# A change to a kernel

A Trainium2 kernel in raw Bass. Each change is traced through the code before it is run; then its result is given, and at the end why.

## The inputs

From the reference program:

~~~python
kernel_name = 'mk_gnn_resnorm_d4_gnn_r8_8b0f88'
~~~

The reference program's inputs, by name, type and shape:

~~~text
x: float32 [12500, 32]
src: int32 [212500]
dst: int32 [212500]
edge_attr_3: float32 [212500, 3]
L0_gnn_W1: float32 [32, 64]
L0_gnn_b1: float32 [64]
L0_gnn_W2: float32 [64, 64]
L0_gnn_b2: float32 [64]
L0_gnn_W3: float32 [64, 64]
L0_gnn_b3: float32 [64]
L0_gnn_W4: float32 [64, 32]
L0_gnn_b4: float32 [32]
L2_gnn_W1: float32 [64, 32, 32]
L2_gnn_R1: float32 [32, 32]
L2_gnn_b1: float32 [32]
L2_gnn_g1: float32 [32]
L2_gnn_be1: float32 [32]
L2_gnn_W2: float32 [64, 32, 32]
L2_gnn_R2: float32 [32, 32]
L2_gnn_b2: float32 [32]
L2_gnn_g2: float32 [32]
L2_gnn_be2: float32 [32]
L2_gnn_W3: float32 [64, 32, 32]
L2_gnn_R3: float32 [32, 32]
L2_gnn_b3: float32 [32]
L2_gnn_g3: float32 [32]
L2_gnn_be3: float32 [32]
L3_gnn_w: float32 [4, 32, 32]
L3_gnn_fc_w: float32 [1, 64]
L3_gnn_fc_b: float32 [1]
L3_gnn_bias: float32 [32]
~~~

## The kernel

This version passes the check below. Parts that the changes do not touch are left out, as marked.

~~~python
from contextlib import ExitStack
import concourse.bass as bass
from concourse import mybir
F32 = mybir.dt.float32
BF16 = mybir.dt.bfloat16
F16 = mybir.dt.float16
I32 = mybir.dt.int32
ALU = mybir.AluOpType
ACT = mybir.ActivationFunctionType
AX = mybir.AxisListType
P = 128
N = 12500
# ... lines 13 to 18 left out
G = 16
TW = 12
GW = 144
SUB = 4
SUBS = G // SUB
AHEAD = 8
BASIS_AT = (0, 2, 4, 6)
ET = 1664
RING = 4
TURNS = ET // (RING * G)
HALVES = RING * TURNS
WIN = P
# ... lines 31 to 36 left out
LINEAR = ["gin1", "gin2", "gcn1", "gcn2"]
LW = 12
DT = 832
DENSE = {"gin1": 416, "gin2": 640, "gcn1": DT, "gcn2": DT}
UNIT = {"gin1": 32, "gin2": 40, "gcn1": 32, "gcn2": 32}
NEAR_TURNS = {"gin1": 13, "gin2": 8, "gcn1": 13, "gcn2": 13}
# ... lines 43 to 46 left out
OCT = 8
HIS = 11
NCH = 9
CODES = NCH * HIS * LW
GROUP = NCH * HIS * LW * OCT
# ... lines 52 to 70 left out
def near_halves(p):
    return (ET - DENSE.get(p, 0)) // G
class Signal:
    WAY = ["close"]
    def __init__(self, sem, plan, lead=0, wide=None):
        self.sem, self.lead = sem, lead
        self.plans = {"close": plan, "wide": plan if wide is None else wide}
        self.bases = {}
        for way, events in self.plans.items():
            n, self.bases[way] = 0, {}
            for phase in events:
                self.bases[way][phase] = n
                n += events[phase]
    @property
    def plan(self):
        return self.plans[self.WAY[0]]
    def events(self, phase):
        return self.plan[phase]
    def done(self, phase, k):
        return k + (self.bases[self.WAY[0]][phase] + self.lead + 1)
def build(nc, x, src_tile, dst_tile, dst_base, half_base, src_row, dst_ext, attr_tile, gW1, gb1, gW2, gb2, gW3, gb3,
          gW4, gb4, sW, sR, sb_, sg, sbe, aw, fc_w, fc_b, abias, out):
    ctx = ExitStack()
    with ctx:
        def sb(name, shape, dt=F32):
            return ctx.enter_context(nc.sbuf_tensor(name, shape, dt))
        def sem(name):
            return ctx.enter_context(nc.semaphore(name))
# ... lines 99 to 108 left out
        ROW["gin2"], ROW["collect"] = HID, L3ROW
        PASSES = ["gin1", "gin2", "gcn1", "gcn2", "sp1", "sp2", "sp3", "collect", "apply"]
        SPLINE = ["sp1", "sp2", "sp3"]
        big = sb("big", [P, SCAL * ET])
        acc = big[:, 0:NP + WIN]
        rowch = big[:, :].rearrange("p (c e) -> p c e", c=SCAL)
        nodes = sb("nodes", [P, SCAL * ET])
        yn = nodes[:, 0:NT * C].rearrange("p (t c) -> p t c", c=C)
        rn = nodes[:, NT * C:2 * NT * C].rearrange("p (t c) -> p t c", c=C)
        tb_at = SCAL * ET - NT * HID
        tb_h = nodes[:, tb_at:tb_at + NT * HID].rearrange("p (t c) -> p t c", c=HID)
        tb = nodes[:, tb_at:tb_at + NT * C].rearrange("p (t c) -> p t c", c=C)
        tb_att = nodes[:, tb_at:tb_at + NT * L3ROW].rearrange("p (t c) -> p t c", c=L3ROW)
        tilech = nodes[:, :].rearrange("p (c t) -> p c t", c=SCAL)
        all_src = nodes[:, (SCAL - 1) * ET:].bitcast(I32)
        all_attr = nodes[:, (SCAL - 4) * ET:(SCAL - 1) * ET]
        xn = sb("xn", [P, NT, C])
        xc_flat = sb("xc", [P, NT * C])
        xc = xc_flat[:, :].rearrange("p (t c) -> p t c", c=C)
        loc = sb("loc", [P, ET + G])
        firsts_of = sb("firsts_of", [33, ET], I32)
        base = firsts_of[0:1, :]
        offs = firsts_of[32:33, :]
        code = xc_flat[:, 0:DT]
        src_lo = xc_flat[:, DT:2 * DT]
        src_i = xc_flat[:, 2 * DT:3 * DT].bitcast(I32)
        low = xc_flat[:, 0:NT * HID // 2].bitcast(BF16).rearrange("p (t c) -> p t c", c=HID)
        staged_counts = nodes[:, 0:GROUP].bitcast(BF16).rearrange("p (s n) -> p s n", s=2)
        code_i = nodes[:, 0:CODES].bitcast(I32)
        src_hi = nodes[:, CODES:CODES + DT]
        x_left = nodes[:, 0:NT * C].rearrange("p (t c) -> p t c", c=C)
        code_at = GROUP
        code_oh = nodes[:, code_at:code_at + 2 * CODES].bitcast(BF16).rearrange("p (s n) -> p s n", s=4)
        code_at += 2 * CODES
        lo_oh = nodes[:, code_at:code_at + SUB * P].bitcast(BF16).rearrange("p (s t n) -> p s t n", s=2, n=P)
        code_at += SUB * P
        code_iota = nodes[:, code_at:code_at + CODES // 2].bitcast(F16)
        def piece(p, r):
            n = UNIT[p] // OCT * (GROUP // NCH)
# ... lines 148 to 190 left out
        oh_near2 = carve(2 * G * LW).rearrange("p (h t j) -> p h t j", h=2, j=LW)
# ... lines 192 to 196 left out
        oh_near1 = carve(2 * G * LW).rearrange("p (h t j) -> p h t j", h=2, j=LW)
# ... lines 198 to 261 left out
        abr = sb("abr", [P, C])
        idx = sb("idx", [P, RING, G], I32)
        car = sb("car", [P, SCAL])
        pen8 = sb("pen8", [P, SCAL])
        carr = sb("carr", [SCAL, P])
        penr = sb("penr", [SCAL, P])
        carry = sb("carry", [SCAL, P + 1])
        init = sb("init", [P, SCAL])
        ps = ctx.enter_context(nc.psum_tensor("ps", [P, 8, 512], F32))
        oh_close = ps[:, 6, 0:2 * G * TW].rearrange("p (h t j) -> p h t j", h=2, j=TW)
        places = ps[:, 7, 0:GW]
        weights = ps[:, 0:HEADS, 0:MOST]
        near_basis = ps[:, 7, 0:2 * G * KS].rearrange("p (h t k) -> p h t k", h=2, k=KS)
        halves, subs = HALVES, HALVES * SUBS
        AGGREGATES = [p for p in PASSES if p != "collect"]
        near_subs = {p: near_halves(p) * SUBS for p in LINEAR}
        every = {p: subs for p in AGGREGATES}
        made_u = {p: subs for p in SPLINE + ["apply"]}
        chunked = sum(SIZES) // G
# ... lines 281 to 287 stand in the diff
        ut_ready = Signal(sem("ut_ready"), {}, lead=2, wide={p: subs for p in SPLINE})
        z_ready = Signal(sem("z_ready"), {}, lead=4, wide={p: 2 * subs for p in SPLINE})
        y_ready = Signal(sem("y_ready"), {}, lead=4 * SUBS, wide={p: 2 * subs for p in SPLINE})
        msg_ready = Signal(sem("msg_ready"), {}, wide={p: 2 * subs for p in SPLINE})
        v_ready = Signal(sem("v_ready"), {p: ET for p in SPLINE}, lead=2 * G, wide={})
        mom_ps = Signal(sem("mom_ps"), {p: ET for p in SPLINE}, lead=8, wide={})
        mom_added = Signal(sem("mom_added"), {p: ET for p in SPLINE}, lead=8, wide={})
        mom_zero = Signal(sem("mom_zero"), {p: halves + 2 for p in SPLINE}, wide={})
        agg_ps = Signal(sem("agg_ps"), {p: halves + 1 for p in SPLINE}, lead=2, wide={})
        agg_added = Signal(sem("agg_added"), {**{p: halves + 1 for p in SPLINE}, "apply": chunked}, lead=2, wide={})
        lo_made = Signal(sem("lo_made"), {"gin1": DT // SUB}, wide={})
        code_made = Signal(sem("code_made"), {"gin1": DT}, wide={})
        built = Signal(sem("built"), {"gin1": DT}, lead=4, wide={})
        evicted = Signal(sem("evicted"), {"gin1": DT}, lead=2, wide={})
        units = {p: DENSE[p] // UNIT[p] for p in UNIT}
        adds = {p: UNIT[p] for p in UNIT}
        piece_used = Signal(sem("piece_used"), {p: units[p] * NCH for p in UNIT}, lead=3, wide={})
        unit_added = Signal(sem("unit_added"), {p: units[p] * adds[p] for p in UNIT}, lead=2 * max(adds.values()), wide={})
# ... lines 306 to 321 left out
        scal_copied = Signal(sem("scal_copied"), {"collect": halves}, lead=RING)
# ... lines 323 to 329 left out
        bas_ready = Signal(sem("bas_ready"), {}, lead=2, wide={"gin1": halves})
# ... lines 331 to 346 left out
        NODE = ["gin1", "gin2", "gcn1", "gcn2", "sp1", "sp2", "sp3", "apply"]
        HIDDEN = ["gin1", "gin2"]
        hid_ps = Signal(sem("hid_ps"), {p: BLOCKS for p in HIDDEN})
        hid_ready = Signal(sem("hid_ready"), {p: BLOCKS for p in HIDDEN}, lead=2)
        fm_ps = Signal(sem("fm_ps"), {"gin1": BLOCKS})
        out_ps = Signal(sem("out_ps"), {p: BLOCKS for p in NODE}, lead=2)
        out_done = Signal(sem("out_done"), {p: BLOCKS for p in NODE}, lead=4)
        fm_done = Signal(sem("fm_done"), {"gin1": BLOCKS}, lead=1)
# ... lines 355 to 357 left out
        turned_ps = Signal(sem("turned_ps"), {p: BLOCKS for p in TURNED}, lead=2)
        turned = Signal(sem("turned"), {p: BLOCKS for p in TURNED}, lead=2)
        proj_ps = Signal(sem("proj_ps"), {p: BLOCKS for p in PROJ}, lead=2)
        proj_done = Signal(sem("proj_done"), {p: BLOCKS for p in PROJ}, lead=2)
# ... lines 362 to 365 left out
        cstaged = Signal(sem("cstaged"), {}, wide={"rows": SCAL, "tiles": HEADS})
        cturn_ps = Signal(sem("cturn_ps"), {}, lead=2, wide={"rows": SCAL, "tiles": HEADS})
        cturned = Signal(sem("cturned"), {}, lead=1, wide={"rows": SCAL, "tiles": HEADS})
        LEADS = {"pe": [sums_ready, ut_ps, z_ready, mom_ps, agg_ps, out_ps, turned_ps, proj_ps, cturn_ps],
                 "dve": [added, u_ready, y_ready, v_ready, mom_added, agg_added, bas_ready, out_done, proj_done,
# ... lines 371 to 373 left out
        def lead_in(eng, name):
            for s in LEADS[name]:
                eng.sem_inc(s.sem, s.lead)
# ... lines 377 to 389 left out
        def ring_uses(p, close, r):
            n = 0
            for q in PASSES[:PASSES.index(p)]:
                ring = ring_of(q, close)
                n += (near_halves(q) if close else halves) // ring if r < ring else 0
# ... lines 395 to 400 left out
        def gin1_subs(o):
            return [divmod(m, SUBS) for m in range(3 * o, 3 * o + 3)]
        def gin1_chunk(o, x, first):
            if first:
                c = 3 * (o - (STEPS - 3)) + x
            elif o == 0:
                c = 0 if x == 1 else NCH
            else:
                c = 2 * o - 1 + x if x < 2 else NCH
            return c if 0 <= c < NCH else None
        def gin1_loads(o, b, first):
            place = {(max(o, 1), 3): [2 * o + 1], (o, 6): [2 * o + 2]}
            if first:
                place = {(4, 3): [0, 1], (5, 3): [2], (5, 6): [3], (6, 0): [4], (6, 3): [5], (6, 6): [6], (7, 0): [7],
                         (7, 3): [8]}
            return [c for c in place.get((o, b), []) if c < NCH]
# ... lines 417 to 424 stand in the diff
            hpt = near_halves(p) // NEAR_TURNS[p]
            steps, left = [], [(j, s) for j in range(hpt) for s in range(SUBS)]
            for c in range(UPT * NCH):
                upto = (c + 1) * hpt * SUBS // (UPT * NCH)
                steps.append((divmod(c, NCH), [left.pop(0) for _ in range(upto - (hpt * SUBS - len(left)))]))
            return hpt, steps
        def hold(eng, name, s, value):
            eng.wait_ge(s, value)
            if name == "pool":
                eng.sem_inc(asked_pool, 1)
        def quarter_landed(eng, name, p, r, s, uses):
            hold(eng, name, quarter_in[r][s], uses * (16 * SUB) + 16 * SUB * TURNS * SPLINE.index(p))
        def half_landed(eng, name, p, r, uses):
            if p in SPLINE:
                for s in range(SUBS):
                    quarter_landed(eng, name, p, r, s, uses)
            else:
                hold(eng, name, gathered[p][r], uses * (16 * G))
        def rows(p, r):
            w = {"gin1": C + 4, "apply": L3ROW}.get(p) or ROW[p]
            return work[:, r * G * w:(r + 1) * G * w].rearrange("p (t c) -> p t c", c=w)
        def one_hot_rows(p):
            return oh if p in SPLINE or p == "apply" else oh_rows
        def acc_rows(p):
            return {"gin1": C + 1, "gin2": HID, "apply": P}.get(p, C)
        def flat(bank, n, rows_=P):
            return ps[0:rows_, bank:bank + -(-n // 512), :].rearrange("p b n -> p (b n)")[:, 0:n]
# ... lines 452 to 473 left out
        def _(sp):
# ... lines 475 to 485 left out
            def index_loads(p, close=True):
                near, ring = close and p in UNIT, ring_of(p, close)
                turns, hpt = (NEAR_TURNS[p], near_halves(p) // NEAR_TURNS[p]) if near else (TURNS, RING)
                first = DENSE[p] if near else 0
                if near and p == "gin1":
                    def load_idx(i, j):
                        r, use = j % ring, (hpt // ring) * i + j // ring
                        if not (isinstance(use, int) and use == 0):
                            sp.wait_ge(gathered[p][r], use * (16 * G))
                        sp.dma_start(idx[:, r, :],
                                     src_tile[:, bass.ds((hpt * i + j) * G + first, G)]).then_inc(idx_in[r], 16)
                    for j in range(ring):
                        load_idx(0, j)
                    with sp.Fori(0, turns - 1) as i:
                        for j in range(hpt):
                            load_idx(i, j + ring)
                    for j in range(hpt - ring):
                        load_idx(turns - 1, j + ring)
                    return
                with sp.Fori(0, turns) as i:
                    for j in range(hpt):
                        k, r, h = hpt * i + j, j % ring, j % 2
                        tile0 = k * G + first
                        use = (hpt // ring) * i + j // ring
                        if p != "apply":
# ... lines 511 to 520 left out
                        if p == "apply":
                            sp.wait_ge(u_ready.sem, u_ready.done(p, SUBS * (k - 2) + SUBS - 1))
                            sp.dma_start(rows(p, h).rearrange("p t c -> p (t c)"),
# ... lines 524 to 533 left out
            def load_rows(q, j):
                first, n, before = chunk_halves(q)
                k, m = first + j, before + j
                sp.wait_ge(u_ready.sem, u_ready.done("apply", SUBS * (m - 2) + SUBS - 1))
# ... lines 538 to 551 left out
            def rest(close):
# ... lines 553 to 579 left out
                if not close:
# ... lines 581 to 584 left out
                    index_loads("apply", close)
# ... lines 586 to 593 left out
        def _(pool):
# ... lines 595 to 605 left out
            def gathers(p, close=True):
                near, ring = close and p in UNIT, ring_of(p, close)
                turns, hpt = (NEAR_TURNS[p], near_halves(p) // NEAR_TURNS[p]) if near else (TURNS, RING)
                if near and p != "gin1":
                    before = LINEAR[LINEAR.index(p) - 1]
# ... lines 611 to 622 left out
                def half(k, r, use, held):
# ... lines 624 to 628 left out
                    else:
                        hold(pool, "pool", sums_ready.sem, sums_ready.done(p, SUBS * (k - ring) + SUBS - 1))
                    if not held:
                        hold(pool, "pool", idx_in[r], (use + 1) * 16 + 16 * ring_uses(p, close, r))
                    for t in range(G):
                        tile = (DENSE[p] if near else 0) + k * G + t if held else 0
                        place = all_src[:, tile:tile + 1] if held else idx[:, r, t:t + 1]
                        pool.indirect_dma_start(
                            out=rows(p, r)[:, t, 0:ROW[p]], out_offset=None, in_=TABLE[p],
                            in_offset=bass.IndirectOffsetOnAxis(ap=place, axis=0),
                        ).then_inc(quarter_in[r][t // SUB] if p in SPLINE else gathered[p][r], 16)
                if close and p not in ("gin1", "gin2"):
                    hold(pool, "pool", all_src_in, 16)
                    for k in range(near_halves(p) if near else HALVES):
                        half(k, k % ring, k // ring, True)
                    return
                with pool.Fori(0, turns) as i:
                    for j in range(hpt):
                        half(hpt * i + j, j % ring, (hpt // ring) * i + j // ring, False)
# ... lines 648 to 652 left out
        def _(pe):
# ... lines 654 to 659 left out
            def window_sums(p, k, h, s, rhs_row):
                g = SUBS * k + s
                pe.wait_ge(added.sem, added.done(p, SUB * (g - 2) + SUB - 1))
                for q in range(SUB):
                    m = acc_rows(p)
                    last = nc.tensor.matmul(ps[0:m, 6 + s % 2, q * WIN:(q + 1) * WIN], rhs_row(q),
                                            one_hot_rows(p)[:, h, s * SUB + q, :], start=True, stop=True)
                last.then_inc(sums_ready.sem, 1)
# ... lines 668 to 686 left out
            def edge_pass(p):
                with pe.Fori(0, TURNS) as i:
                    for r in range(RING):
                        k, h = RING * i + r, r % 2
                        hold(pe, "pe", onehot_ready.sem, onehot_ready.done(p, k))
                        if p in SPLINE:
                            turns_of_rows(p, k, 0)
                            turns_of_rows(p, k, 1)
                            for s in range(SUBS):
                                kernels_product(p, k, s, 0)
                                kernels_product(p, k, s, 1)
                                if s >= 1:
                                    message_sums(p, k, h, s - 1)
                                    if s + 1 < SUBS:
                                        turns_of_rows(p, k, s + 1)
                            message_sums(p, k, h, SUBS - 1)
                        elif p == "apply":
                            for s in range(SUBS):
                                hold(pe, "pe", u_ready.sem, u_ready.done(p, SUBS * k + s))
                                window_sums(p, k, h, s, lambda q: u0[:, s % 2, q, :])
                        else:
                            hold(pe, "pe", gathered[p][r], (i + 1) * (16 * G))
                            for s in range(SUBS):
# ... lines 710 to 720 stand in the diff
                if b % SUB == 0:
                    hold(pe, "pe", lo_made.sem, lo_made.done("gin1", n // SUB))
                hold(pe, "pe", code_made.sem, code_made.done("gin1", n))
                pe.wait_ge(evicted.sem, evicted.done("gin1", n - 2))
                for q in range(3):
                    w = CODES // 3
                    last = nc.tensor.matmul(ps[:, 3 * (b % 2) + q, 0:w], lo_oh[:, (b // SUB) % 2, b % SUB, :],
                                            code_oh[:, b % 4, q * w:(q + 1) * w], start=True, stop=True)
                last.then_inc(built.sem, 1)
            def piece_product(p, c, r, landed, sides):
                groups = UNIT[p] // OCT
                hold(pe, "pe", piece_in[r], landed * 16)
                for hi in range(HIS):
                    t = c * HIS + hi
                    if t >= NT:
                        continue
                    got = piece(p, r)[:, :, hi * OCT * LW:(hi + 1) * OCT * LW]
                    for part, m, bank, at_ in sides if t < NT - 1 else sides[::-1]:
                        to = ps[0:m, bank, at_:at_ + UNIT[p] * LW].rearrange("p (g n) -> p g n", g=groups)
                        last = nc.tensor.matmul(to, part[:, t, 0:m], got, start=(t == 0 and m == sides[0][1]),
                                                stop=(t == NT - 1 and m == sides[0][1]))
                last.then_inc(piece_used.sem, 1)
            def near_gin1(p):
                hpt = near_halves(p) // NEAR_TURNS[p]
                def dense(unit, c):
                    if c == 0:
                        hold(pe, "pe", unit_added.sem, unit_added.done(p, adds[p] * unit - 1))
                    uses = (NCH + 1) // 2 if c % 2 == 0 else NCH // 2
                    piece_product(p, c, c % 2, unit * uses + (c // 2 + 1), [(parts1, SPLIT1, 7, 0)])
                def turn_(i, first=False):
                    for o in range(STEPS):
                        for x, (j, s) in enumerate(gin1_subs(o)):
                            k, h, r = hpt * i + j, j % 2, j % 3
                            if s == 0:
                                hold(pe, "pe", onehot_ready.sem, onehot_ready.done(p, k))
                                hold(pe, "pe", gathered[p][r], ((hpt // 3) * i + (j // 3 + 1)) * (16 * G))
                            near_sums(p, k, h, s, lambda q: rows(p, r)[:, s * SUB + q, 0:acc_rows(p)])
                            for b in range(3 * x, min(3 * x + 3, OCT)):
                                build_counts(OCT * (STEPS * i + o) + b, b)
                            c = gin1_chunk(o, x, first)
                            if c is not None:
                                dense(i, c)
                pe.wait_ge(parts_ready, 1)
                turn_(0, first=True)
                with pe.Fori(0, NEAR_TURNS[p] // 2) as i:
                    turn_(2 * i + 1)
                    turn_(2 * i + 2)
            def near_pass(p):
                hpt, steps = near_plan(p)
                npr, n_in = PIECES[p], pieces_before(p)
                pe.wait_ge(parts_ready, list(UNIT).index(p) + 1)
                with pe.Fori(0, NEAR_TURNS[p]) as i:
                    for c, ((u, ch), subs_) in enumerate(steps):
                        unit, r = UPT * i + u, c % npr
                        if ch == 0:
                            hold(pe, "pe", unit_added.sem, unit_added.done(p, adds[p] * (unit - 1) - 1))
                        sides = [(high_mid, P, u % 2, 0), (low, HID, u % 2, 0)] if p == "gin2" else [(parts3g, 3 * C, u % 2, 0)]
                        piece_product(p, ch, r, (UPT * NCH // npr) * i + (c // npr + 1 + n_in[r]), sides)
                        for j, s in subs_:
                            k, h, rr = hpt * i + j, j % 2, j % RING
                            if s == 0:
                                hold(pe, "pe", onehot_ready.sem, onehot_ready.done(p, k))
                                hold(pe, "pe", gathered[p][rr], ((hpt // RING) * i + (j // RING + 1)) * (16 * G))
                            near_sums(p, k, h, s, lambda q: rows(p, rr)[:, s * SUB + q, 0:acc_rows(p)])
            def moments(p):
                l = SPLINE.index(p)
                def times_kernels(k, h, part):
                    if part == 0:
                        hold(pe, "pe", mom_added.sem, mom_added.done(p, G * k - 1))
                        hold(pe, "pe", mom_zero.sem, mom_zero.done(p, k))
                        hold(pe, "pe", agg_added.sem, agg_added.done(p, k - 2))
                    for kk in range(part * SUBS, (part + 1) * SUBS):
                        last = nc.tensor.matmul(ps[0:C, 4 + h, 0:GW], wk[:, l, kk, :], mom[:, 1 - h, kk, 0:GW],
                                                start=(kk == 0), stop=(kk == K12 - 1))
                    if part == K12 // SUBS - 1:
                        last.then_inc(agg_ps.sem, 1)
                with pe.Fori(0, HALVES // 2) as i:
                    for h in range(2):
                        k = 2 * i + h
                        for t in range(G):
                            n, s = G * k + t, t // SUB
                            if t % SUB == 0:
                                hold(pe, "pe", u_ready.sem, u_ready.done(p, SUBS * k + s))
# ... lines 804 to 815 left out
            def half_sums(p, q):
                first, n, before = chunk_halves(q)
                with pe.Fori(0, n // 2) as i:
                    for h in range(2):
                        k = 2 * i + (h + before)
                        hold(pe, "pe", onehot_ready.sem, onehot_ready.done(p, k))
                        hold(pe, "pe", agg_added.sem, agg_added.done(p, k - 2))
                        for t in range(G):
# ... lines 824 to 828 left out
                            if t % SUB == SUB - 1:
                                last.then_inc(sums_ready.sem, 1)
# ... lines 831 to 880 left out
            def sums_complete(eng, name, p, close):
                if p in added.plan:
                    hold(eng, name, added.sem, added.done(p, added.events(p) - 1))
# ... lines 884 to 887 left out
            def node_phase(p, close):
# ... lines 889 to 891 left out
                def hidden_product(b):
                    hold(pe, "pe", hid_ready.sem, hid_ready.done(p, b - (1 if p == "gin1" else 2)))
                    weight, bank = (w1, 0) if p == "gin1" else (w3, 2 * (b % 2))
                    kk = (SPLIT1 if close else C) if p == "gin1" else 2 * HID if close else HID
                    for c0, c1 in block_halves:
                        last = nc.tensor.matmul(flat(bank, BN, HID)[:, c0:c1], weight[0:kk, :],
# ... lines 898 to 901 left out
                for b in range(BLOCKS):
# ... lines 903 to 916 left out
                    for j in range(BT):
# ... lines 918 to 922 left out
                        elif p == "apply":
# ... lines 924 to 946 left out
            def rest(close):
                (near_gin1 if close else edge_pass)("gin1")
                if close:
                    pe.wait_ge(evicted.sem, evicted.done("gin1", DT - 1))
# ... lines 951 to 953 left out
                for p in LINEAR[1:]:
# ... lines 955 to 965 left out
                if close:
                    for q in range(len(STARTS)):
# ... lines 968 to 970 left out
                        half_sums("apply", q)
                else:
                    chunk_turns("rows", SCAL)
                    carries()
                    chunk_turns("tiles", HEADS)
                    edge_pass("apply")
                node_phase("apply", close)
            two_ways(pe, rest, [asked])
        @block.scalar
        def _(act):
# ... lines 981 to 1002 left out
            def hidden(p):
                bias = {"gin1": b1c, "gin2": b3c}[p]
                def relu(b):
                    bank = 0 if p == "gin1" else 2 * (b % 2)
                    hold(act, "act", hid_ps.sem, hid_ps.done(p, b))
                    hold(act, "act", out_ps.sem, out_ps.done(p, b - 2))
                    nc.scalar.activation(hid[0:HID, b % 2, :], flat(bank, BN, HID), ACT.Relu,
# ... lines 1010 to 1024 left out
                        act.wait_ge(bas_ready.sem, bas_ready.done("gin1", k))
                        act.dma_start(basis_d[:, bass.ds(k * (G * BASIS), G * BASIS)],
                                      bas[:, h, :, :].rearrange("p t k -> p (t k)")).then_inc(bas_out[h], 16)
            def store_counts():
# ... lines 1029 to 1036 left out
                def turn_(i, first=False, last=False):
                    for o in range(STEPS):
                        k, h = STEPS * i + o, o % 2
                        out_ = staged_counts[:, h, :].rearrange("p (q m t w) -> p q m t w", q=3, t=OCT, w=LW)
                        for b in range(OCT):
# ... lines 1042 to 1044 left out
                            nc.scalar.activation(out_[:, :, :, b, :],
                                                 ps[:, 3 * (b % 2):3 * (b % 2) + 3, 0:CODES // 3]
                                                 .rearrange("p q (m w) -> p q m w", w=LW), ACT.Copy).then_inc(evicted.sem, 1)
                            for c in gin1_loads(o, b, first):
                                load_piece(i, c)
                        act.wait_ge(evicted.sem, evicted.done("gin1", OCT * k + OCT - 1))
# ... lines 1051 to 1089 left out
            def collect():
                with act.Fori(0, TURNS) as i:
                    for r in range(RING):
                        k = RING * i + r
                        hold(act, "act", gathered["collect"][r], (i + 1) * (16 * G))
                        act.dma_start(edge_rows[:, bass.ds(k * (G * L3ROW), G * L3ROW)],
                                      rows("collect", r).rearrange("p t c -> p (t c)")).then_inc(rows_out[r], 16)
                        nc.scalar.activation(tilech[:, :, bass.ds(k * G, G)],
                                             rows("collect", r)[:, :, C:L3ROW].rearrange("p t c -> p c t"),
                                             ACT.Copy).then_inc(scal_copied.sem, 1)
            def collect_in_chunks():
                def keep(k):
                    r, got = k % RING, []
                    hold(act, "act", gathered["collect"][r], (k // RING + 1) * (16 * G))
                    act.dma_start(edge_rows[:, k * (G * L3ROW):(k + 1) * (G * L3ROW)],
                                  rows("collect", r).rearrange("p t c -> p (t c)")).then_inc(rows_out[r], 16)
                    for q in range(len(STARTS)):
                        first, n, _ = chunk_halves(q)
                        if first <= k < first + n:
                            to = tile_of[q % 2][:, :, (k - first) * G:(k - first + 1) * G]
                            last = nc.scalar.activation(to, rows("collect", r)[:, :, C:L3ROW].rearrange("p t c -> p c t"), ACT.Copy)
# ... lines 1111 to 1130 left out
            def chunk_turns(name, n):
                with act.Fori(0, n // 2) as i:
                    for h in range(2):
# ... lines 1134 to 1136 left out
                        if name == "rows":
# ... lines 1138 to 1150 left out
            def rest(close):
# ... lines 1152 to 1164 left out
                for p in ("gcn1", "gcn2"):
                    turn(LINEAR[LINEAR.index(p) - 1])
# ... lines 1167 to 1178 left out
                else:
                    collect()
                    chunk_turns("rows", SCAL)
# ... lines 1182 to 1187 left out
        def _(dve):
# ... lines 1189 to 1215 left out
            def over_tiles(row):
                return row.unsqueeze(1).broadcast_to([P, NT, C])
# ... lines 1218 to 1283 left out
            def node_phase(p, close):
                if p in added.plan:
                    dve.wait_ge(added.sem, added.done(p, added.events(p) - 1))
# ... lines 1287 to 1292 left out
                for b in range(BLOCKS):
# ... lines 1294 to 1302 left out
                    elif p == "apply":
# ... lines 1304 to 1335 left out
            def one_hots(p, k, h):
                hold(dve, "dve", sums_ready.sem, sums_ready.done(p, SUBS * (k - 2) + SUBS - 1))
                v.tensor_tensor(one_hot_rows(p)[:, h, :, :], iota_f[:, 0:WIN].unsqueeze(1).broadcast_to([P, G, WIN]),
                                loc[:, bass.ds(k * G, G)].unsqueeze(2).broadcast_to([P, G, WIN]),
                                ALU.is_equal).then_inc(onehot_ready.sem, 1)
            def one_hots_ahead(p, k, h, s):
                hold(dve, "dve", sums_ready.sem, sums_ready.done(p, SUBS * (k - 2) + s))
                tiles = slice(s * SUB, (s + 1) * SUB)
                ins = v.tensor_tensor(oh_rows[:, h, tiles, :], iota_f[:, 0:WIN].unsqueeze(1).broadcast_to([P, SUB, WIN]),
                                      loc[:, bass.ds(k * G + s * SUB, SUB)].unsqueeze(2).broadcast_to([P, SUB, WIN]),
                                      ALU.is_equal)
                if s == SUBS - 1:
                    ins.then_inc(onehot_ready.sem, 1)
            def add_windows(p, k, s, firsts):
                m, g = acc_rows(p), SUBS * k + s
                hold(dve, "dve", sums_ready.sem, sums_ready.done(p, g))
                for q in range(SUB):
                    window = acc[0:m, bass.ds(firsts[s * SUB + q], WIN)]
                    dve.wait_ge(added.sem, added.done(p, SUB * g + q - 1))
                    v.tensor_tensor(window, window, ps[0:m, 6 + s % 2, q * WIN:(q + 1) * WIN], ALU.add)\
                     .then_inc(added.sem, 1)
            def weight_rows(p, k, h, r, s, close=False, uses=None):
# ... lines 1358 to 1360 left out
                if p == "apply":
                    hold(dve, "dve", sums_ready.sem, sums_ready.done(p, g - 2))
# ... lines 1363 to 1369 left out
                v.tensor_tensor(u0[:, s % 2, :, :].rearrange("p t (a c) -> p t a c", c=C),
                                rows(p, r)[:, t0:t0 + SUB, 0:C].unsqueeze(2).broadcast_to([P, SUB, 4, C]),
# ... lines 1372 to 1383 left out
            def edge_pass(p):
                if p in LINEAR:
                    for s in range(SUBS):
                        one_hots_ahead(p, 0, 0, s)
                with dve.Fori(0, TURNS) as i:
                    tl = TurnLink(i, 4 * RING) if p == "gin1" else None
                    for r in range(RING):
                        k, h = RING * i + r, r % 2
                        dve.load(regs, base[0:1, bass.ds(k * G, G)])
                        firsts = [dve.snap(r, min_val=0, max_val=N) for r in regs]
                        if p in SPLINE:
# ... lines 1395 to 1399 left out
                            for s in range(SUBS):
# ... lines 1401 to 1404 left out
                                if s >= 1:
                                    add_windows(p, k, s - 1, firsts)
                            add_windows(p, k, SUBS - 1, firsts)
                        elif p == "apply":
# ... lines 1409 to 1412 left out
                            for s in range(SUBS):
                                add_windows(p, k, s, firsts)
                                if s + 2 < SUBS:
                                    weight_rows(p, k, h, h, s + 2)
                        else:
                            if p == "gin1":
                                make_basis(tl, 2 * i + r // 2, h)
                            for s in range(SUBS):
                                add_windows(p, k, s, firsts)
                                one_hots_ahead(p, k + 1, 1 - h, s)
                if p == "gin1":
                    tl.close(TURNS)
            def near_one_hots(p, k, h):
                hold(dve, "dve", sums_ready.sem, sums_ready.done(p, SUBS * (k - 2) + SUBS - 1))
                v.tensor_tensor(oh_near(p)[:, h, :, :], iota_f[:, 0:LW].unsqueeze(1).broadcast_to([P, G, LW]),
                                loc[:, bass.ds(k * G + DENSE[p], G)].unsqueeze(2).broadcast_to([P, G, LW]),
                                ALU.is_equal).then_inc(onehot_ready.sem, 1)
# ... lines 1430 to 1442 stand in the diff
                    hold(dve, "dve", built.sem, built.done("gin1", n - SUB - 1))
                    for q in range(SUB):
                        ins = v.tensor_scalar(lo_oh[:, (b // SUB) % 2, q, :], code_iota[:, 0:P],
                                              src_lo[:, bass.ds(n + q, 1)], None, ALU.is_equal)
                    ins.then_inc(lo_made.sem, 1)
                hold(dve, "dve", built.sem, built.done("gin1", n - 4))
                v.tensor_scalar(code_oh[:, b % 4, :], code_iota, code[:, bass.ds(n, 1)], None,
                                ALU.is_equal).then_inc(code_made.sem, 1)
            def near_gin1(p):
                hpt = near_halves(p) // NEAR_TURNS[p]
                def add_octs(unit, octs, n_added):
                    dve.wait_ge(added.sem, added.done(p, n_added - 1))
                    add_unit(p, unit, [(SPLIT1, 7, 0)], octs)
                    dve.wait_ge(unit_added.sem, unit_added.done(p, adds[p] * unit + OCT * (octs[-1] + 1) - 1))
                def turn_(i, first=False, last=False):
                    for o in range(STEPS):
                        n, n_added = OCT * (STEPS * i + o), SUB * SUBS * hpt * i + 3 * SUB * o
                        if o == 0 and not first:
                            add_octs(i - 1, [OCTS - 1], n_added)
# ... lines 1462 to 1468 stand in the diff
                                code_one_hots(n + 4 + 2 * x, 4 + 2 * x)
                                code_one_hots(n + 5 + 2 * x, 5 + 2 * x)
                        if not (last and o == STEPS - 1):
                            for b in range(4):
                                code_one_hots(n + OCT + b, b)
                        if not first and o >= STEPS - OCTS + 1:
                            add_octs(i, [o - (STEPS - OCTS + 1)], n_added + 3 * SUB)
                    if first:
                        add_octs(0, list(range(OCTS - 1)), SUB * SUBS * hpt)
                    if last:
                        add_octs(i, [OCTS - 1], SUB * SUBS * hpt * (i + 1))
                OCTS, turns = UNIT[p] // OCT, NEAR_TURNS[p]
                near_one_hots(p, 0, 0)
                for b in range(4):
                    code_one_hots(b, b)
                turn_(0, first=True)
# ... lines 1485 to 1489 left out
            def add_unit(p, unit, sides, octs=None):
                octs = range(UNIT[p] // OCT) if octs is None else octs
                hold(dve, "dve", piece_used.sem, piece_used.done(p, NCH * unit + (NCH - 1)))
                for t0 in (oct_ * OCT for oct_ in octs):
                    firsts = firsts_from(unit * UNIT[p] + t0, OCT)
                    for t in range(OCT):
                        for e, (m, bank, from_) in enumerate(sides):
                            n = adds[p] * unit + (t0 + t) * len(sides) + e
                            at_ = from_ + (t0 + t) * LW
                            window = acc[0:m, bass.ds(firsts[t], LW)]
                            dve.wait_ge(unit_added.sem, unit_added.done(p, n - 1))
                            v.tensor_tensor(window, window, ps[0:m, bank, at_:at_ + LW], ALU.add)\
                             .then_inc(unit_added.sem, 1)
            def near_pass(p):
                hpt, steps = near_plan(p)
                turns = NEAR_TURNS[p]
                def add_octs(unit, u, octs, n_added):
                    dve.wait_ge(added.sem, added.done(p, n_added - 1))
                    add_unit(p, unit, [(P if p == "gin2" else 3 * C, u % 2, 0)], octs)
                    dve.wait_ge(unit_added.sem, unit_added.done(
                        p, adds[p] * unit + OCT * (octs[-1] + 1) - 1))
                def turn_(i, first=False):
                    n_added = 0
                    for (u, ch), subs_ in steps:
                        if 1 <= ch <= UNIT[p] // OCT and not (first and u == 0):
# ... lines 1515 to 1521 stand in the diff
                dve.wait_ge(acc_clear, BLOCKS * list(UNIT).index(p))
                near_one_hots(p, 0, 0)
                turn_(0, first=True)
                with dve.Fori(1, turns) as i:
                    turn_(i)
                add_octs(UPT * turns - 1, UPT - 1, list(range(UNIT[p] // OCT)), added.events(p))
            def split_rows(p):
                if p == "gin1":
                    high, mid, lo = (parts1[:, :, q:q + C] for q in (0, C + 1, 2 * C + 1))
                    left, src = x_left, xn[:, :, :]
                    link(v.memset(parts1[:, :, C:C + 1], 1.0))
                elif p == "gin2":
                    dve.wait_ge(stored, 16 * PARTS)
                    high, mid, lo, left, src = (high_mid[:, :, 0:HID], high_mid[:, :, HID:], low, tb_h, tb_h)
                else:
                    high, mid, lo = (parts3g[:, :, q * C:(q + 1) * C] for q in range(3))
                    left, src = xc[:, :, :], tb
                link(v.tensor_copy(high, src))
                link(v.tensor_tensor(left, src, high, ALU.subtract))
                link(v.tensor_copy(mid, left))
                link(v.tensor_tensor(lo, left, mid, ALU.subtract))
                dve.sem_inc(parts_ready, 1)
            def moments(p):
                def close_one_hots(k, h):
                    v.tensor_tensor(oh_close[:, h, :, :], iota_f[:, 0:TW].unsqueeze(1).broadcast_to([P, G, TW]),
                                    loc[:, bass.ds(k * G, G)].unsqueeze(2).broadcast_to([P, G, TW]),
# ... lines 1548 to 1578 left out
                def add_moments(k, h, t, at_):
# ... lines 1580 to 1583 left out
                    to = mom[:, h, :, bass.ds(at_, TW)]
# ... lines 1585 to 1641 left out
            def half_sums(p, q):
                first, n, before = chunk_halves(q)
                def add_half(j, h, to_node):
                    m = j + before
                    hold(dve, "dve", sums_ready.sem, sums_ready.done(p, SUBS * m + SUBS - 1))
# ... lines 1647 to 1649 left out
                def weigh(j, h, uses):
                    m = j + before
                    hold(dve, "dve", sums_ready.sem, sums_ready.done(p, SUBS * (m - 2) + SUBS - 1))
                    v.tensor_tensor(near_half[:, h, :, :], places.unsqueeze(1).broadcast_to([P, G, GW]),
                                    xc_flat[:, bass.ds((j + first) * G, G)].unsqueeze(2).broadcast_to([P, G, GW]),
                                    ALU.is_equal).then_inc(onehot_ready.sem, 1)
                    hold(dve, "dve", rows_in[h], uses * 16)
                    for s in range(SUBS):
                        hold(dve, "dve", sums_ready.sem, sums_ready.done(p, SUBS * (m - 1) + s))
# ... lines 1659 to 1676 left out
            def chunk_turns(name, n):
                with dve.Fori(0, n // 2) as i:
                    for h in range(2):
                        c = 2 * i + h
                        hold(dve, "dve", cturn_ps.sem, cturn_ps.done(name, c - 2))
                        if name == "rows":
# ... lines 1683 to 1776 left out
            for r in range(RING):
                link(v.memset(rows("gin1", r)[:, :, C:], 1.0))
# ... lines 1779 to 1787 left out
            link(v.memset(loc[:, ET:], 0.0))
# ... lines 1789 to 1794 left out
            link(v.tensor_tensor(loc[:, 0:ET], target.bitcast(I32), first_target.bitcast(I32), ALU.subtract))
# ... lines 1796 to 1798 left out
            link(v.scalar_tensor_tensor(target, target, float(LW - GW), loc[:, 0:ET], ALU.add, ALU.max))
# ... lines 1800 to 1804 left out
            link(v.tensor_scalar(far_i[:, :], far[0:1, :], LW - 0.5, None, ALU.is_gt))
# ... lines 1806 to 1810 left out
            def rest(close):
# ... lines 1812 to 1817 left out
                if close:
# ... lines 1819 to 1824 left out
                    link(v.scalar_tensor_tensor(code, src_hi, float(LW), loc[:, 0:DT], ALU.mult, ALU.add))
                    split_rows("gin1")
                    near_gin1("gin1")
                    dve.wait_ge(unit_added.sem, unit_added.done("gin1", unit_added.events("gin1") - 1))
# ... lines 1829 to 1832 left out
                dve.wait_ge(added.sem, added.done("gin1", added.events("gin1") - 1))
# ... lines 1834 to 1844 left out
                dve.wait_ge(fm_done.sem, fm_done.done("gin1", BLOCKS - 1))
# ... lines 1846 to 1890 left out
                if close:
                    link(v.memset(acc[:, :], 0.0))
                    places_in_half()
                    for q in range(len(STARTS)):
                        attention_chunk(q)
                        half_sums("apply", q)
                else:
# ... lines 1898 to 1901 left out
                    chunk_turns("rows", SCAL)
# ... lines 1903 to 1906 left out
                    edge_pass("apply")
                node_phase("apply", close)
# ... lines 1909 to 1951 left out
~~~

## The check

Each version is built for the chip and then run in the instruction-level simulator with its race detector on. The run must end, and the outputs must be finite and agree with the reference within bounds. A version can fail by a data race, a semaphore race, a deadlock, NaN or inf, wrong values, a read of memory that it has not written, or a refusal by the build. The simulator fills memory that was never written with NaN and refuses most reads of bytes that still belong to an earlier tile.

## Change 1, to the kernel above

~~~diff
--- before.py
+++ after.py
@@ -281,7 +281,7 @@
         onehot_ready = Signal(sem("onehot_ready"), {**{p: near_halves(p) + 1 for p in LINEAR}, "apply": chunked},
                               wide={p: halves + (p in LINEAR) for p in AGGREGATES})
         sums_ready = Signal(sem("sums_ready"), {**near_subs, "apply": chunked * SUBS}, lead=RING * SUBS, wide=every)
-        added = Signal(sem("added"), {p: SUB * near_subs[p] for p in LINEAR}, lead=2 * SUB,
+        added = Signal(sem("added"), {p: SUB * near_subs[p] for p in LINEAR}, lead=2 * SUBS * SUB,
                        wide={p: ET for p in AGGREGATES})
         u_ready = Signal(sem("u_ready"), {**made_u, "apply": chunked * SUBS}, lead=RING * SUBS, wide=made_u)
         ut_ps = Signal(sem("ut_ps"), {}, lead=2, wide={p: subs for p in SPLINE})
@@ -417,8 +417,9 @@
         def moment_place(t):
             at_ = 256 * (t % 2)
             return ps[:, (t // 2) % SUB, at_:at_ + K12 * TW]
-        def sums_bank(p, s):
-            return 6 if p == "gin1" else 6 + s % 2
+        def sums_place(p, h, s):
+            bank, at_ = (6, (SUBS * h + s) * SUB * LW) if p == "gin1" else (6 + s % 2, (2 * h + s // 2) * SUB * LW)
+            return lambda m, q: ps[0:m, bank, at_ + q * LW:at_ + (q + 1) * LW]
         def oh_near(p):
             return oh_near1 if p == "gin1" else oh_near2
         def near_plan(p):
@@ -710,11 +711,11 @@
                                 window_sums(p, k, h, s, lambda q: rows(p, r)[:, s * SUB + q, 0:acc_rows(p)])
             def near_sums(p, k, h, s, row):
                 g = SUBS * k + s
-                bank = sums_bank(p, s)
-                pe.wait_ge(added.sem, added.done(p, SUB * (g - (1 if p == "gin1" else 2)) + SUB - 1))
+                place = sums_place(p, h, s)
+                pe.wait_ge(added.sem, added.done(p, SUB * (g - 2 * SUBS) + SUB - 1))
                 for q in range(SUB):
                     m = acc_rows(p)
-                    last = nc.tensor.matmul(ps[0:m, bank, q * LW:(q + 1) * LW], row(q),
+                    last = nc.tensor.matmul(place(m, q), row(q),
                                             oh_near(p)[:, h, s * SUB + q, :], start=True, stop=True)
                 last.then_inc(sums_ready.sem, 1)
             def build_counts(n, b):
@@ -1430,13 +1431,13 @@
             def firsts_from(tile0, n):
                 dve.load(regs[0:n], base[0:1, bass.ds(tile0, n)])
                 return [dve.snap(reg, min_val=0, max_val=N) for reg in regs[0:n]]
-            def add_near(p, k, s, firsts):
-                m, g = acc_rows(p), SUBS * k + s
+            def add_near(p, k, h, s, firsts):
+                m, g, place = acc_rows(p), SUBS * k + s, sums_place(p, h, s)
                 hold(dve, "dve", sums_ready.sem, sums_ready.done(p, g))
                 for q in range(SUB):
                     window = acc[0:m, bass.ds(firsts[q], LW)]
                     dve.wait_ge(added.sem, added.done(p, SUB * g + q - 1))
-                    v.tensor_tensor(window, window, ps[0:m, sums_bank(p, s), q * LW:(q + 1) * LW], ALU.add)\
+                    v.tensor_tensor(window, window, place(m, q), ALU.add)\
                      .then_inc(added.sem, 1)
             def code_one_hots(n, b):
                 if b % SUB == 0:
@@ -1462,7 +1463,7 @@
                         firsts = firsts_from(n_added + DENSE[p], 3 * SUB)
                         for x, (j, s) in enumerate(gin1_subs(o)):
                             k = hpt * i + j
-                            add_near(p, k, s, firsts[SUB * x:SUB * (x + 1)])
+                            add_near(p, k, j % 2, s, firsts[SUB * x:SUB * (x + 1)])
                             if s == 0:
                                 near_one_hots(p, k + 1, (j + 1) % 2)
                             if x < 2:
@@ -1515,7 +1516,7 @@
                             add_octs(UPT * i + (u - 1), (u - 1) % UPT, [ch - 1], SUB * (SUBS * hpt * i + n_added))
                         for j, s in subs_:
                             k = hpt * i + j
-                            add_near(p, k, s, firsts_from(k * G + (s * SUB + DENSE[p]), SUB))
+                            add_near(p, k, j % 2, s, firsts_from(k * G + (s * SUB + DENSE[p]), SUB))
                             if s == 0:
                                 near_one_hots(p, k + 1, (j + 1) % 2)
                             n_added += 1
~~~

### Trace

1. The hunks in order.
   - `added`: lead goes from 2*SUB = 8 to 2*SUBS*SUB = 32.
   - `sums_bank` becomes `sums_place(p, h, s)`: gin1 uses eight column slots in bank 6, and the others use four slots in each of banks 6 and 7.
   - `near_sums` (PE): new place, and it waits on `added` for g - 8 instead of g - 1 (gin1) or g - 2.
   - `add_near` (DVE): gains `h` and reads the new place.
   - Two callers pass `j % 2`.

2. Slot ranges. A slot is SUB*LW = 48 fp32 columns. For gin1, at_ = (4h + s)*48, so (0,0) is 0:48, (0,3) is 144:192, (1,0) is 192:240 and (1,3) is 336:384. The last stays below 512, inside one 2 KiB bank. For gin2 and the gcn passes, at_ = (2h + s//2)*48 in bank 6 + s%2. Slot (h=1, s=3) is bank 7, 144:192. The eight (h, s) pairs give eight separate places in both layouts.

3. Does `h` alternate across turn borders? h is j % 2 while k = hpt*i + j, so hpt must be even. gin1: near_halves = (1664-416)/16 = 78, and 78/13 = 6. gin2: (1664-640)/16 = 64, and 64/8 = 8. gcn: (1664-832)/16 = 52, and 52/13 = 4. All are even, so h equals k % 2 and a slot returns exactly eight subs later. PE has `h = j % 2` in `near_gin1` and `near_pass`, and DVE passes `j % 2` for the same (j, s). Both sides name the same bytes.

4. WAR on a slot. PE waits for `added.done(p, SUB*(g-8)+SUB-1)`, which is base + 4g - 29 + 33 = base + 4g + 4.
   - gin1 g=0: 4, met by the lead of 32.
   - g=7: 32, still met by the lead.
   - g=8: 36, reached after the four adds of sub 0, the sub that last used slot 0.
   - g=311, the last: 1248, which is 32 + 1216 = 32 + 4*304, so subs 0..303 are added and slot 303 is the one reused.
   
   The count is exact. Each add increments on its own completion, and each waits for the one before it, so a value cannot stand for a different set of adds.

5. RAW. `add_near` holds `sums_ready.done(p, g)`, incremented by the last of the four matmuls. The Trainium skill's TensorE page says matmuls complete in program order, so one increment covers all four. This is unchanged.

6. Do other users of `added` depend on the old lead? `done` adds `self.lead` and `lead_in` increments by `s.lead`, so both move together. `window_sums` at g=0 waits -5 + 33 = 28, met by 32; at g=2 it waits 36, after four adds. `sums_complete`, the DVE chain `added.done(p, SUB*g+q-1)` and the `add_octs` waits all go through `done`. `unit_added` already has a lead of 2*40 = 80, so 32 is not an unusual `sem_inc`.

7. Can passes overlap now? At gin2 g=0 the threshold alone would allow 28 adds of gin1 to be outstanding. gin1's last subs sit in bank 6 and gin2 g=0 writes bank 6 slot 0. Before that, `near_pass` waits `parts_ready` for index 1 + 1 = 2. That increment comes from `split_rows("gin2")`, after DVE's `dve.wait_ge(added.sem, added.done("gin1", added.events("gin1") - 1))`. All gin1 reads are therefore finished. For the gcn passes, `node_phase` on DVE waits for the last add of the preceding pass, and `split_rows` again gates PE.

8. What did the narrower wait order besides the slot?
   - One-hot buffers: DVE waits for `sums_ready` of k-2 before rewriting half h, and PE waits for `onehot_ready` of k.
   - Gathered rows: pool holds `sums_ready` of k - ring, and PE holds `gathered`.
   - Dense banks: gin1 c=0 holds `unit_added` for adds*unit - 1, and `near_pass` holds the unit two back.
   - Counts: `evicted` for n-2 before banks 0..5 are rewritten.
   
   None of these goes through `added`. PE's lead is also bounded by DVE: `near_one_hots(k+1)` follows the adds of (k, 0), so PE reaches at most sub 3 of half k+1.

9. Deadlock? PE waits for strictly less than before and DVE's program order is unchanged, so no new cycle arises. In the first turn, `near_one_hots(p, 0, 0)` precedes the adds, PE makes sub 0, and DVE adds it and makes half 1. The chain moves.

10. `has_written`. Each near matmul is `start=True, stop=True`, so clearing bits over bank 6 or 7 affects only groups still accumulating there. gin1's dense group accumulates in bank 7 while its near sums stay in bank 6. The other passes accumulate in banks u % 2 = 0 or 1. Clearing bits leaves data in place, so unread slots survive.

11. Is a bank shared by two engines at once? In gin1, PE may now write sub 1 (bank 6, 48:96) while DVE reads sub 0 (bank 6, 0:48). In gin2, sub 2 and sub 0 share bank 6 likewise. The Trainium skill's PSUM page calls TensorE write against VectorE read on one bank and quadrant a collision, even at disjoint columns. The old waits prevented it and nothing printed orders it now. Does the check report it? `moment_place` puts tiles t=0 and t=1 in one bank at 0 and 256, `mom_ps` has ET events, one per tile, and `mom_added` has lead 8 for eight places. That accounting fits PE writing t=1 while DVE adds t=0 from the same bank, in a version that passes. The wait inside `moments` (lines 804 to 815) is left out, so this is strong evidence and not proof. By bytes, the accesses are disjoint and ordered.

12. Does something else live in the new columns? The printed PSUM views are `oh_close` (bank 6), `places` and `near_basis` (bank 7) and `weights` (banks 0 up). `oh_close` is written in `moments`, `places` belongs to the close apply part, and no printed line of the linear passes uses `near_basis`. Its writers are left out. gin1 gains columns 48:384 of bank 6, and the others gain 48:192.

13. Legality and names. Outputs are fp32 PSUM slices of 12 columns, and each add has one PSUM input. `place` is called immediately, so no late binding of q occurs. Both printed calls of `add_near` have the new argument. Any use of `sums_bank` in omitted lines cannot be seen.

14. Weighing. Slot reuse, lead arithmetic, parity and pass borders all close. The riskiest new access is PE writing a neighbouring slot of bank 6 during DVE's read. Its bytes are protected by `pe.wait_ge(added.sem, added.done(p, SUB * (g - 2 * SUBS) + SUB - 1))`, and the moments layout suggests the check tolerates shared banks. The forecast is a pass, with a bank-conflict report as the main alternative.

Verdict before the run: it passes the check (chance of passing: 80 in 100).

### Result

The version failed with a data race.

~~~text
PsumBankConflict: PSUM bank conflict (core 0): PE WRITE(ps) and the earlier DVE READ(ps) both use PSUM bank 6, partitions 0-31, and nothing orders them: the earlier instruction is DVE instruction #73 and engine PE is only synchronized with DVE instructions through #68.
Prior Instruction I-46235 : DVE TensorTensor out=[dt.float32@big_set:R[DVE_tmp_46238][[13312, 33], [1, 12]]] in=[dt.float32@big_set:R[DVE_tmp_46238][[13312, 33], [1, 12]], dt.float32@ps_set+3108:[[4096, 33], [1, 12]]] op=AluOpType.add  update:S[added]++1
Current Instruction I-30689 :  PE Matmult wait:S[added]>=8 out=[dt.float32@ps_set+3120:[[4096, 33], [1, 12]]] in=[dt.float32@work_set+1776:[[11144, 128], [1, 12]], dt.float32@work_set+144:[[11144, 128], [1, 33]]] start_tensor_calc=True stop_tensor_calc=True tile_size=(128, 64) tile_position=(0, 0) 
~~~

## Trying a fix

Step 11 found it: PE's write at `ps` byte 3120 and DVE's read at 3108 share bank 6, under `added>=8`. `near_sums` must wait for every earlier `gin1` add; other passes can alternate banks by half, if DVE awaits the whole half.

~~~diff
--- before.py
+++ after.py
@@ -419,5 +419,5 @@
             return ps[:, (t // 2) % SUB, at_:at_ + K12 * TW]
         def sums_place(p, h, s):
-            bank, at_ = (6, (SUBS * h + s) * SUB * LW) if p == "gin1" else (6 + s % 2, (2 * h + s // 2) * SUB * LW)
+            bank, at_ = (6, (SUBS * h + s) * SUB * LW) if p == "gin1" else (6 + h, s * SUB * LW)
             return lambda m, q: ps[0:m, bank, at_ + q * LW:at_ + (q + 1) * LW]
         def oh_near(p):
@@ -713,5 +713,6 @@
                 g = SUBS * k + s
                 place = sums_place(p, h, s)
-                pe.wait_ge(added.sem, added.done(p, SUB * (g - 2 * SUBS) + SUB - 1))
+                free = g if p == "gin1" else SUBS * (k - 1)
+                pe.wait_ge(added.sem, added.done(p, SUB * free - 1))
                 for q in range(SUB):
                     m = acc_rows(p)
@@ -1434,5 +1435,5 @@
             def add_near(p, k, h, s, firsts):
                 m, g, place = acc_rows(p), SUBS * k + s, sums_place(p, h, s)
-                hold(dve, "dve", sums_ready.sem, sums_ready.done(p, g))
+                hold(dve, "dve", sums_ready.sem, sums_ready.done(p, g if p == "gin1" else SUBS * k + SUBS - 1))
                 for q in range(SUB):
                     window = acc[0:m, bass.ds(firsts[q], LW)]
~~~

In `gin1` every earlier add precedes a bank 6 write. Elsewhere PE fills one bank while DVE drains the other, and half k waits for half k-2: 48 at k=2, the lead of 32 plus 16 adds. The new risk is deadlock, since DVE now waits for sub 3. Each dense unit holds whole halves (8 or 16 subs), so no circular wait appears. Left-out users of bank 7 remain a smaller risk. Chance of passing: 86 in 100.

The patched version passed the check.

The pass confirms the orders the patch gives both layouts; a chip was not run. The fault is cured; no further printed place shows it, and the left-out users of bank 7 could not be read. The message shows the fault in `gin1` only; that the other passes had it too follows from the code. `gin1` gives up its run-ahead, so its eight places bring none. Elsewhere DVE starts a half's adds after its fourth sub. No run tested either layout's hunk alone. "`ps` byte 3120" is false: the offsets count fp32 elements. "48 at k=2" omits the pass's base: `gin2` waits for 1296.

## Why change 1 failed

The deciding rule is in the message and on the Trainium skill's PSUM page: order by bank and quadrant, not by byte. That page measured a TensorE write against a VectorE read at disjoint columns as `PSUM_COLLISION`, with wrong read data, so a chip is harmed when the two overlap in time. Before the change, `gin1` waited for sub g - 1 on its one bank; the others waited for g - 2 over two.

The trace in hindsight. Step 11 had the pair of slots, the rule and the missing order. It then asked "Does the check report it?" and dismissed the fault by analogy with `moment_place`. Eight slots and a lead of 8 do not show that PE writes t=1 while DVE reads t=0. The step itself admitted that the wait was unseen, so that layout could not outweigh a stated rule.

The printed code pointed the other way: the removed `g - (1 if p == "gin1" else 2)` matched `6 if p == "gin1" else 6 + s % 2`, one bank against two, and `window_sums` waits for g - 2 over two banks. The distance in the wait was the number of banks. The patched version again ties each wait to the use of a whole bank.

Step 8 asked what the narrower wait ordered besides the slot, and its list left out the answer: it kept PE's writes out of a bank whose adds were still being read. In step 11's closing "disjoint and ordered", "disjoint" is right between slots, but "ordered" holds for reuse of the same slot and not for this pair: the write of sub 1 and the reads of sub 0 have no order. Step 14 is right that its wait protects the bytes, for slot reuse eight subs later, but that wait leaves the bank unprotected; the step repeated the error by leaning on the moments layout. Step 4's arithmetic (36 at g=8, 1248 at g=311) is right but answers only the byte question. The thresholds in steps 6 and 7 recount correctly.

To carry over. When a change packs more PSUM slots into a bank and lengthens the reuse wait to match the slot count, recompute at the first trips whether the TensorE write of one slot is ordered, before or after, against another engine's accesses to every other slot in that bank and quadrant. Disjoint columns do not close it.
